# A change to a kernel

A Trainium2 kernel in raw Bass. Each change is traced through the code before it is run; then its result is given, and at the end why.

## The inputs

From the reference program:

~~~python
kernel_name = 'mk_seq_preln_d1_jaxref_r8_4cb5c0'
_drawn_inputs = setup_inputs
def setup_inputs(seed: int=0):
    np.random.seed(seed)
    _w = jnp.asarray
    def _L0_attn_setup():
        import jax, jax.numpy as jnp
        import numpy as np
        HEADS = 16
        DIM_HEAD = 64
        EPS = 1e-08
        key = jax.random.key(seed)
        ks = jax.random.split(key, 5)
        B, N, D = (2, 256, 128)
        inner = HEADS * DIM_HEAD
        return {'x': jax.random.normal(ks[0], (B, N, D), jnp.float32), 'Wq': jax.random.normal(ks[1], (D, inner), jnp.float32) * D ** (-0.5), 'Wkv': jax.random.normal(ks[2], (D, 2 * inner), jnp.float32) * D ** (-0.5), 'Wo': jax.random.normal(ks[3], (inner, D), jnp.float32) * inner ** (-0.5), 'bo': jax.random.normal(ks[4], (D,), jnp.float32) * 0.02}
    _L0_attn_in = _L0_attn_setup()
    def _L0_ffn_setup():
        import jax, jax.numpy as jnp
        import numpy as np
        E, H, I = (8, 128, 64)
        NG, TKG, TOPK = (4, 2, 4)
        SCALE = 2.5
        def _mlp(x, wg, wu, wd):
            return jax.nn.silu(x @ wg) * (x @ wu) @ wd
        key = jax.random.key(seed)
        ks = jax.random.split(key, 8)
        s = 0.02
        return {'hidden_states': jax.random.normal(ks[0], (32, 32, H), jnp.float32), 'gate_w': jax.random.normal(ks[1], (E, H), jnp.float32) * np.float32(np.sqrt(2.0 / H)), 'correction_bias': jnp.zeros((E,), jnp.float32), 'Wg': jax.random.normal(ks[2], (E, H, I), jnp.float32) * s, 'Wu': jax.random.normal(ks[3], (E, H, I), jnp.float32) * s, 'Wd': jax.random.normal(ks[4], (E, I, H), jnp.float32) * s, 'Wg_s': jax.random.normal(ks[5], (H, I), jnp.float32) * s, 'Wu_s': jax.random.normal(ks[6], (H, I), jnp.float32) * s, 'Wd_s': jax.random.normal(ks[7], (I, H), jnp.float32) * s}
    _L0_ffn_in = _L0_ffn_setup()
    _d = {'L0_attn_x': _L0_attn_in['x'], 'L0_attn_Wq': _L0_attn_in['Wq'], 'L0_attn_Wkv': _L0_attn_in['Wkv'], 'L0_attn_Wo': _L0_attn_in['Wo'], 'L0_attn_bo': _L0_attn_in['bo'], 'L0_ffn_gate_w': _L0_ffn_in['gate_w'], 'L0_ffn_correction_bias': _L0_ffn_in['correction_bias'], 'L0_ffn_Wg': _L0_ffn_in['Wg'], 'L0_ffn_Wu': _L0_ffn_in['Wu'], 'L0_ffn_Wd': _L0_ffn_in['Wd'], 'L0_ffn_Wg_s': _L0_ffn_in['Wg_s'], 'L0_ffn_Wu_s': _L0_ffn_in['Wu_s'], 'L0_ffn_Wd_s': _L0_ffn_in['Wd_s']}
    _x0 = _d['L0_attn_x']
    _d['L0_attn_x'] = jax.random.normal(jax.random.fold_in(jax.random.key(seed), 1), (4, 1024, 128), dtype=_x0.dtype)
    del _x0
    return _d
def setup_inputs(seed=0):
    import zlib
    import numpy as np
    out = dict(_drawn_inputs(seed))
    spreads = {'L0_ffn_correction_bias': (0.0, 0.8)}
    factors = {'L0_attn_bo': 2.799,
     'L0_ffn_gate_w': 8.0,
     'L0_ffn_Wg': 8.0,
     'L0_ffn_Wu': 8.0,
     'L0_ffn_Wd': 8.0,
     'L0_ffn_Wg_s': 8.0,
     'L0_ffn_Wu_s': 8.0,
     'L0_ffn_Wd_s': 8.0}
    for name, (base, spread) in spreads.items():
        noise = np.random.default_rng([zlib.crc32(name.encode()), seed]).standard_normal(out[name].shape)
        drawn = base * np.exp(spread * noise) if base else spread * noise
        out[name] = jnp.asarray(drawn.astype(out[name].dtype))
    for name, factor in factors.items():
        out[name] = (out[name] * factor).astype(out[name].dtype)
    return out
~~~

## The kernel

This version passes the check below. Parts that the changes do not touch are left out, as marked.

~~~python
from contextlib import ExitStack
import concourse.bass as bass
from concourse import mybir
from concourse.alu_op_type import AluOpType as ALU
F32 = mybir.dt.float32
F32R = mybir.dt.float32r
ACT = mybir.ActivationFunctionType
AX = mybir.AxisListType
P = 128
BANK = 512
LN_EPS = 1e-5
DEN_EPS = 1e-8
TOPK_EPS = 1e-20
ROUTED_SCALE = 2.5
TOPK, TOP_GROUPS = 4, 2
STEPS = 16
BLOCKS = STEPS // 2
FIRST_T, SECOND_T = 1, 0
# ... lines 19 to 23 left out
           7: ((3, 1, True),)}
# ... lines 25 to 31 stand in the diff
    eng.wait_ge(sem, value)
def build(nc, x, Wq, Wkv, Wo, bo, gate_wT, bias, Wg, Wu, Wd, Wg_s, Wu_s, Wd_s, out):
    B, N, D = x.shape
    INNER = Wq.shape[1]
    DH = 64
    HP = INNER // P
    PAIRS = B * HP
    TB = N // P
    TILES = B * TB
    TT = TB // 2
    E, _, I = Wg.shape
    EI = E * I
    KD = EI // P
    NG = 4
    GS = E // NG
    QSCALE = float(DH) ** -0.5
    HALF = N // 2
    GT = HALF // P
# ... lines 50 to 56 left out
    with ctx:
        def sb(name, shape, dt=F32):
            return ctx.enter_context(nc.sbuf_tensor(name, shape, dt))
        def pb(name, shape):
            return ctx.enter_context(nc.psum_tensor(name, shape, F32))
        def sem(name):
            return ctx.enter_context(nc.semaphore(name))
        ident = sb("ident", [P, P])
        later = sb("later", [P, P])
        earlier = sb("earlier", [P, E, E])
# ... lines 67 to 80 left out
        std = sb("std", [P, TILES])
        rstd = sb("rstd", [P, TILES])
# ... lines 83 to 89 left out
        q_low_swap = [sb(f"q_low_swap{i}", [P, N], F32R) for i in range(2)]
        k_high_swap = [sb(f"k_high_swap{i}", [P, HALF], F32R) for i in range(2)]
# ... lines 92 to 98 stand in the diff
        neg_max = sb("neg_max", [P, STEPS])
        exp_sum = sb("exp_sum", [P, STEPS])
        den = sb("den", [P, STEPS])
        rden = sb("rden", [P, STEPS])
        GROUPS_F = TILES // GT
        CHUNKS = KD + 1
        ffn_in = xT[:].rearrange("p (t d) -> p t d", d=D)
        ffn_T = [xT[:, g * HALF:(g + 1) * HALF] for g in range(GROUPS_F)]
        ffn_T_high = [b[:, i * HALF:(i + 1) * HALF]
                      for b in (q_high_swap[0], k_high[0], q_high_swap[1], k_high[1]) for i in range(2)]
# ... lines 109 to 113 left out
        ws_low = k_low_swap[0][:, 0:4 * I].rearrange("p (o c) -> p o c", o=2)
# ... lines 115 to 123 stand in the diff
        biased = sb("biased", [P, TB, E])
        group_score = sb("group_score", [P, TB, NG])
        tie_g, above_g = sb("tie_g", [P, TB, NG, NG]), sb("above_g", [P, TB, NG, NG])
        rank_g, keep_g = sb("rank_g", [P, TB, NG]), sb("keep_g", [P, TB, NG])
        choice = sb("choice", [P, TB, E])
        tie_e, above_e = sb("tie_e", [P, TB, E, E]), sb("above_e", [P, TB, E, E])
        rank_e = sb("rank_e", [P, TB, E])
# ... lines 131 to 137 stand in the diff
        o_ps = pb("o_ps", [P, BANK])
        m_ps = pb("m_ps", [P, BANK])
# ... lines 140 to 155 left out
        std_ready = sem("std_ready")
# ... lines 157 to 163 left out
        wide_ready = sem("wide_ready")
        swapped = sem("swapped")
        v_filled = sem("v_filled")
        v_taken = sem("v_taken")
# ... lines 168 to 170 left out
        exp_done = sem("exp_done")
# ... lines 172 to 174 left out
        t_ready = [sem("t_ready_long"), sem("t_ready_short")]
        t_taken = [sem("t_taken_long"), sem("t_taken_short")]
        pv_done = sem("pv_done")
        o_taken = sem("o_taken")
        projected = sem("projected")
# ... lines 180 to 185 stand in the diff
        w_high_ready = sem("w_high_ready")
        w_low_ready = sem("w_low_ready")
        f_logits = sem("f_logits")
        f_scores = sem("f_scores")
        g_link = sem("g_link")
        f_rtotal = sem("f_rtotal")
        f_weight = sem("f_weight")
        f_weight_T = sem("f_weight_T")
        f_weight_T_taken = sem("f_weight_T_taken")
        weight_rows_written = sem("weight_rows_written")
# ... lines 196 to 206 left out
        block = ctx.enter_context(nc.Block())
# ... lines 208 to 211 left out
        def tile_cols(t):
            return slice(t * P, (t + 1) * P)
# ... lines 214 to 233 left out
        def _(sp):
# ... lines 235 to 253 left out
            sp.dma_start(wshared[:, 0:I], Wg_s).then_inc(w_loaded, 16)
            sp.dma_start(wshared[:, I:2 * I], Wu_s).then_inc(w_loaded, 16)
            sp.dma_start(wd[:, 0:KD, :], Wd_t).then_inc(w_loaded, 16)
            sp.dma_start(wd[0:I, KD, :], Wd_s).then_inc(w_loaded, 16)
# ... lines 258 to 263 stand in the diff
                for into, part in ((q_high_swap[i], q_high[i]), (q_low_swap[i], q_low[i])):
                    swap(into, part, 0, slice(0, N), DH)
                    swap(into, part, DH, slice(0, N), 0)
                sp.wait_ge(low_ready, m * 4 - 1)
                for into, part in ((k_high_swap[i], k_high[i]), (k_low_swap[i], k_low[i])):
                    swap(into, part, 0, half(0), DH)
# ... lines 270 to 286 stand in the diff
                        sp.dma_start(expert_w[g % 2][a * I:(a + 1) * I, c, :],
                                     weight_rows[g // 2, 2 * c + a, half(g % 2)].partition_broadcast(I))\
                            .then_inc(expert_w_loaded[g % 2][c], 16)
        @block.gpsimd
        def _(pool):
# ... lines 292 to 325 left out
            def low_T(g):
                pool.wait_ge(f_T_taken, g + 1)
                nc.gpsimd.tensor_tensor(ffn_T_low[g], ffn_T[g], ffn_T_high[g].bitcast(F32),
                                        ALU.subtract).then_inc(f_T_low, 1)
            for n in range(PAIRS):
                for e in range(BLOCKS):
                    for k in (FIRST_T, SECOND_T):
                        scale(n * BLOCKS + e, k)
                    if UNITS[e][0] in "qk" and n + 1 < PAIRS:
# ... lines 335 to 342 stand in the diff
                pool.wait_ge(expert_w_loaded[g % 2][c], (g // 2 + 1) * 2 * 16)
                if c == 0:
# ... lines 345 to 356 stand in the diff
            def take_xT(b, c, bank):
                sc.wait_ge(normed_T, b * 2 + c + 1)
                nc.scalar.copy(xT[:, b * N + c * HALF:b * N + (c + 1) * HALF], bank).then_inc(xT_ready, 1)
# ... lines 360 to 379 left out
            def exps(block, k):
                s, t = 2 * block + k, tile_of(block, k)
                at_least(sc, t_ready[k], block - P_SLOTS // 2 + 1)
                sc.wait_ge(max_ready, s + 1)
                nc.scalar.activation(probs[s % P_SLOTS][:, 0:(t + 1) * P], s_ps[k][:, 0:(t + 1) * P],
                                     ACT.Exp, bias=neg_max[:, s % STEPS:s % STEPS + 1],
                                     accum_out=exp_sum[:, s % STEPS:s % STEPS + 1]).then_inc(exp_done, 1)
# ... lines 387 to 396 stand in the diff
                sc.wait_ge(filled, (m - 1) * 4 + i + 1)
                at_least(sc, low_ready, (m - 1) * 4 + i - 1)
                nc.scalar.activation(wide[i % 2][:], m_ps[:], ACT.Copy,
                                     scale=QSCALE if what == "q" else 1.0).then_inc(wide_ready, 1)
            def take_heads(n, c):
                sc.wait_ge(pv_done, n * 4 + 2 * (c + 1))
                at_least(sc, projected, (n - 1) * 2 + c + 1)
                nc.scalar.copy(heads[:, half(c)], o_ps[:]).then_inc(o_taken, 1)
            def take_unit(n, e):
# ... lines 406 to 410 left out
                if n == 0:
                    for b, c, units_bank in LATER_X.get(e, ()):
# ... lines 413 to 434 stand in the diff
                    exps(block, 1)
# ... lines 436 to 450 stand in the diff
                        sc.wait_ge(w_loaded, CONST_LOADS * 16)
# ... lines 452 to 472 stand in the diff
                nc.scalar.activation(sig[n % 4][0:rows, :], s_ps[k][0:rows, 0:HALF], ACT.Sigmoid).then_inc(f_sig, 1)
            def store(g):
                sc.wait_ge(f_result, g + 1)
                sc.dma_start(out_t[:, g * GT:(g + 1) * GT, :],
                             result[g % 2].rearrange("p (t d) -> p t d", d=D)).then_inc(stored[g % 2], 16)
# ... lines 478 to 499 stand in the diff
                store(g)
            for done in stored:
                sc.wait_ge(done, GROUPS_F // 2 * 16)
        @block.vector
        def _(dve):
            links = [0]
            def link(ins):
                links[0] += 1
                ins.then_inc(stat_link, 1)
                dve.wait_ge(stat_link, links[0])
            def spread(first, end):
                some = slice(first, end)
                me, mo = stats[:, some, 1], stats[:, some, 4]
                nc.vector.tensor_tensor(mean2[:, some], me, mo, ALU.add)
                nc.vector.tensor_tensor(diff[:, some], me, mo, ALU.subtract)
                link(nc.vector.tensor_tensor(m2[:, some], stats[:, some, 2], stats[:, some, 5], ALU.add))
                nc.vector.tensor_scalar(mean[:, some], mean2[:, some], 0.5, None, ALU.mult)
                link(nc.vector.scalar_tensor_tensor(var[:, some], diff[:, some], 0.25, diff[:, some],
                                                    ALU.mult, ALU.mult))
                link(nc.vector.scalar_tensor_tensor(var[:, some], m2[:, some], 1.0 / D, var[:, some],
                                                    ALU.mult, ALU.add))
                nc.vector.tensor_scalar(var[:, some], var[:, some], LN_EPS, None, ALU.add)\
                    .then_inc(var_ready, 1)
            def statistics(tiles):
                for t in tiles:
                    last = nc.vector.bn_stats(stats[:, t, :], stream[:, t, :])
                return last
# ... lines 527 to 578 left out
            def add(n, c):
                b = n // HP
                dve.wait_ge(projected, n * 2 + c + 1)
                dve.wait_ge(bo_added, b + 1)
                twos = slice(0, 4, 3) if c == 0 else slice(1, 3)
                dst = stream[:].rearrange("p (u t) d -> p u t d", t=4)[:, 2 * b:2 * b + 2, twos, :]
                nc.vector.tensor_tensor(dst, m_ps[:].rearrange("p (u t d) -> p u t d", u=2, t=2), dst,
                                        ALU.add).then_inc(added, 1)
            def normalise_ffn(tiles, ends):
                for tile in tiles:
                    last = nc.vector.tensor_scalar(ffn_in[:, tile, :], stream[:, tile, :], mean[:, tile:tile + 1],
                                                   rstd[:, tile:tile + 1], ALU.subtract, ALU.mult)
                if ends:
                    last.then_inc(f_normed, 1)
# ... lines 593 to 642 stand in the diff
                    if n == 0:
                        for b, c, _ in LATER_X.get(e, ()):
# ... lines 645 to 651 left out
                    row_max(block, 1)
# ... lines 653 to 673 stand in the diff
                        high = ws_high.bitcast(F32)
                        nc.vector.tensor_tensor(ws_low[:, 0, :], wshared[:], high[:, 0, :], ALU.subtract)
# ... lines 676 to 694 stand in the diff
                some = sig[n % 4][0:rows, :]
                dve.wait_ge(f_sig, n + 1)
                nc.vector.tensor_tensor(some, s_ps[k][0:rows, 0:HALF], some, ALU.mult).then_inc(f_silu, 1)
# ... lines 698 to 709 left out
            last_b = TILES - TB
            for g in range(GROUPS_F):
                for c in range(CHUNKS):
                    activate(g, c)
# ... lines 714 to 741 stand in the diff
        def _(pe):
# ... lines 743 to 780 left out
            def project(n, c):
                pe.wait_ge(o_taken, n * 2 + c + 1)
                in_columns(m_ps, heads[:, half(c)], wo[:, n % HP, :]).then_inc(projected, 1)
# ... lines 784 to 800 left out
            def transposes(block, k):
# ... lines 802 to 809 left out
                for j in range(tile_of(block, k) + 1):
                    for r in range(2):
                        rows = slice(r * DH, (r + 1) * DH)
                        last = nc.tensor.transpose(turned[:, r, j * DH:(j + 1) * DH],
                                                   probs[slot][rows, tile_cols(j)], ident[rows, rows])
                last.then_inc(t_ready[k], 1)
            def values(group, second):
# ... lines 817 to 823 stand in the diff
                    pe.wait_ge(v_taken, n * 2 + 2)
# ... lines 825 to 841 left out
            def turn(g, bank):
                pe.wait_ge(f_normed, g + 1)
                for j in range(GT):
                    last = nc.tensor.transpose(bank[:, tile_cols(j)], ffn_in[:, g * GT + j, :], ident[:])
                last.then_inc(f_T, 1)
            def logits(b, bank):
                for t in range(TB):
                    last = nc.tensor.matmul(bank[:, t * E:(t + 1) * E],
# ... lines 850 to 858 stand in the diff
                    elif n > 0:
                        pe.wait_ge(xT_ready, 2 * B)
                if (what, c) in (("q", 1), ("k", 1)) and fills:
                    pe.wait_ge(wide_ready, n * 4 + PARTS.index((what, c)))
# ... lines 863 to 869 left out
                if what == "v" and fills:
                    if c == 0:
                        pe.wait_ge(wide_ready, n * 4 + 4)
                    else:
                        pe.wait_ge(v_taken, n * 2 + 3)
                    fill_v(n + 1, c)
                if what == "project" and n > 0:
                    if fills and c == 0:
# ... lines 878 to 904 stand in the diff
                            pe.wait_ge(wide_ready, 2)
                        elif units_bank:
                            pe.wait_ge(v_taken, 4)
# ... lines 908 to 918 left out
            for n in range(PAIRS):
                for e in range(BLOCKS):
# ... lines 921 to 927 left out
                    if block == 0:
                        fill_v_first(1, first_bank["v", 1])
# ... lines 930 to 960 stand in the diff
                return nc.tensor.matmul(out_, high, ffn_T_low[g], start=False, stop=True)
            def step(g, c):
                n, k = g * CHUNKS + c, (g * CHUNKS + c) % 2
                at_least(pe, f_act, n - 1)
                if c == 0:
                    pe.wait_ge(f_T_low, g + 1)
                for o, done in ((0, f_gates), (1, f_up)):
                    if c == KD:
                        high, low = ws_high[:, o, :], ws_low[:, o, :]
                    else:
                        some = slice(o * EI + c * P, o * EI + (c + 1) * P)
                        high, low = w_high[:, some], w_low[:, some]
                    wide_products(s_ps[k][:, half(o)], high, low, g).then_inc(done, 1)
            def down(g, j):
                bank = down_ps[g % 2]
                if j == 0:
# ... lines 977 to 980 left out
                    elif g == 1:
                        pe.wait_ge(added, 2 * PAIRS)
                    at_least(pe, f_result, g - 1)
                for c in range(CHUNKS):
# ... lines 985 to 1021 stand in the diff
# ... lines 1022 to 1041 left out
~~~

## The check

Each version is built for the chip and then run in the instruction-level simulator with its race detector on. The run must end, and the outputs must be finite and agree with the reference within bounds. A version can fail by a data race, a semaphore race, a deadlock, NaN or inf, wrong values, a read of memory that it has not written, or a refusal by the build. The simulator fills memory that was never written with NaN and refuses most reads of bytes that still belong to an earlier tile.

## Change 1, to the kernel above

~~~diff
--- before.py
+++ after.py
@@ -25,7 +25,26 @@
 PARTS = (("q", 0), ("q", 1), ("k", 0), ("k", 1))
 FIRST_PARTS = (("k", 0), ("k swap", 0), ("q", 1), ("q swap", 1), ("q", 0), ("q swap", 0), ("k", 1))
 MASKED = -3.0e38
-LAST_UNITS = {0: ("turn", 0), 1: ("turn", 1), 3: ("logits", 0), 4: ("turn", 2), 5: ("turn", 3), 6: ("logits", 1)}
+ROWS_AFTER = (24, 26, 31)
+HIGH_T = (0, 1, 3, 4)
+EXTRAS = {(19, 3): ("turn", 0), (19, 6): ("turn", 1), (20, 1): ("logits", 0), (20, 3): ("turn", 2),
+          (20, 5): ("turn", 3), (20, 6): ("logits", 1), (22, 2): ("weights", 0), (24, 1): ("weights", 1),
+          (26, 6): ("turn", 4), (27, 1): ("turn", 5), (27, 3): ("logits", 2), (29, 3): ("weights", 2)}
+STATISTICS = {(17, 0): range(0, 3), (17, 1): range(3, 6), (17, 3): range(6, 9), (17, 4): range(9, 12),
+              (17, 5): range(12, 14), (17, 6): range(14, 16), (25, 0): range(16, 18), (25, 1): range(18, 20),
+              (25, 3): range(20, 22), (25, 4): range(22, 24)}
+NORMALISED = {(19, 0): range(0, 2), (19, 1): range(2, 4), (19, 3): range(4, 6), (19, 4): range(6, 8),
+              (19, 5): range(8, 10), (19, 6): range(10, 12), (20, 0): range(12, 14), (20, 1): range(14, 16),
+              (26, 3): range(16, 18), (26, 4): range(18, 20), (26, 5): range(20, 22), (26, 6): range(22, 24)}
+FREE_BLOCKS = (0, 1, 3, 4, 5, 6)
+ROUTE_FROM = ((20, 3), (22, 1), (27, 4))
+ROUTE_PARTS = 11
+ROUTED = {}
+for _b, (_n, _e) in enumerate(ROUTE_FROM):
+    _first = _n * len(FREE_BLOCKS) + FREE_BLOCKS.index(_e)
+    for _i in range(ROUTE_PARTS):
+        _n, _k = divmod(_first + _i, len(FREE_BLOCKS))
+        ROUTED[_n, FREE_BLOCKS[_k]] = (_b, _i)
 def at_least(eng, sem, value):
     if isinstance(value, int) and value <= 0:
         return
@@ -92,7 +111,7 @@
         k_low_swap = [sb(f"k_low_swap{i}", [P, HALF], F32R) for i in range(2)]
         v = [sb(f"v{i}", [P, TB, P]) for i in range(2)]
         probs = [sb(f"probs{i}", [P, N]) for i in range(P_SLOTS)]
-        probsT = [sb(f"probsT{i}", [P, TB + 1, 2, P]) for i in range(3)]
+        probsT = [sb(f"probsT{i}", [P, TB + 1, 2, P]) for i in range(2)]
         wide = [sb(f"wide{i}", [P, HALF]) for i in range(2)]
         heads = sb("heads", [P, N])
         normed = heads[:].rearrange("p (t d) -> p t d", d=D)
@@ -115,9 +134,9 @@
         sig = [b[:, i * HALF:(i + 1) * HALF] for b in (probs[5], heads) for i in range(2)]
         actT = [[b[:, i * HALF:(i + 1) * HALF] for b in (probs[3 * p], probs[3 * p + 1]) for i in range(2)]
                 + [probs[2][:, p * HALF:(p + 1) * HALF]] for p in range(2)]
-        expert_w = [probsT[i][:].rearrange("p j h q -> p (j h q)")[:, 0:KD * HALF]
-                    .rearrange("p (c q) -> p c q", c=KD) for i in (2, 0)]
-        weight_T = [sb(f"weight_T{i}", [E, N]) for i in range(2)]
+        expert_w = [sb("expert_w", [P, KD, HALF])[:],
+                    probsT[0][:].rearrange("p j h q -> p (j h q)")[:, 0:KD * HALF].rearrange("p (c q) -> p c q", c=KD)]
+        weight_T = [sb(f"weight_T{i}", [E * TB, P]) for i in range(2)]
         weight_rows = nc.dram_tensor("weight_rows", [B, E, N], F32)
         result = [wqk[:, 1, i * GT * D:(i + 1) * GT * D] for i in range(2)]
         scores = [sb(f"scores{i}", [P, TB, E]) for i in range(2)]
@@ -131,7 +150,7 @@
         picked = sb("picked", [P, TB, E])
         total = sb("total", [P, TB])
         rtotal = sb("rtotal", [P, TB])
-        weight = [sb(f"weight{i}", [P, TB, E]) for i in range(2)]
+        weight = [sb(f"weight{i}", [P, E, TB]) for i in range(2)]
         s_ps = [pb(f"s_ps{i}", [P, N]) for i in range(2)]
         turned = pb("turned", [P, 2, BANK])
         t_ps = [turned[:, i, :] for i in range(2)]
@@ -180,6 +199,7 @@
         added = sem("added")
         f_normed = sem("f_normed")
         f_T = sem("f_T")
+        f_T_wide = sem("f_T_wide")
         f_T_taken = sem("f_T_taken")
         f_T_low = sem("f_T_low")
         w_wide_loaded = sem("w_wide_loaded")
@@ -258,6 +278,10 @@
             def swap(into, part, rows, cols, others):
                 sp.dma_start(into[rows:rows + DH, 0:cols.stop - cols.start].bitcast(F32),
                              part[others:others + DH, cols].bitcast(F32)).then_inc(swapped, 16)
+            def write_rows(b):
+                sp.wait_ge(f_weight_T_taken, b + 1)
+                sp.dma_start(weight_rows[b].rearrange("e (t p) -> (e t) p", p=P),
+                             weight_T[b % 2][:]).then_inc(weight_rows_written, 16)
             for m in range(1, PAIRS):
                 i = m % 2
                 sp.wait_ge(low_ready, m * 4 - 2)
@@ -270,17 +294,19 @@
                 sp.wait_ge(low_ready, m * 4)
                 for into, part in ((k_high_swap[i], k_high[i]), (k_low_swap[i], k_low[i])):
                     swap(into, part, DH, half(1), 0)
+                if m in ROWS_AFTER:
+                    write_rows(ROWS_AFTER.index(m))
             sp.wait_ge(filled, PAIRS * 4 - 4)
             for c, w in ((0, Wg), (1, Wu)):
                 sp.dma_start(w_wide[:, c * EI:(c + 1) * EI].rearrange("h (e i) -> h e i", e=E),
                              w.rearrange("e h i -> h e i")).then_inc(w_wide_loaded, 16)
             for g in range(GROUPS_F):
+                if g == 6:
+                    write_rows(3)
                 if g % 2 == 0:
-                    sp.wait_ge(f_weight_T_taken, g // 2 + 1)
-                    sp.dma_start(weight_rows[g // 2], weight_T[g // 2 % 2][:]).then_inc(weight_rows_written, 16)
-                    sp.wait_ge(weight_rows_written, (g // 2 + 1) * 16)
-                if g < 2:
-                    sp.wait_ge(pv_done, PAIRS * 4 - 2 + g)
+                    sp.wait_ge(weight_rows_written, (g // 2 + 1) * 16 if g == 6 else 3 * 16)
+                if g == 1:
+                    sp.wait_ge(pv_done, PAIRS * 4 - 1)
                 for c in range(KD):
                     at_least(sp, f_weighed, (g - 2) * KD + c + 1 if g >= 2 else 0)
                     for a in range(2):
@@ -335,8 +361,8 @@
                         split(n + 1, *UNITS[e])
                     if n == 0 and e in (2, 4, 7):
                         add_bo((2, 4, 7).index(e) + 1)
-                    if n == PAIRS - 1 and LAST_UNITS.get(e, ("",))[0] == "turn":
-                        low_T(LAST_UNITS[e][1])
+                    if n == PAIRS - 1 and e in HIGH_T:
+                        low_T(HIGH_T.index(e))
             def weigh(g, c):
                 n = g * CHUNKS + c
                 pool.wait_ge(f_act, n + 1)
@@ -345,12 +371,14 @@
                     at_least(pool, f_down, (g - 1) * GT)
                 nc.gpsimd.tensor_tensor(actT[g % 2][c], sig[n % 4], expert_w[g % 2][:, c, :],
                                         ALU.mult).then_inc(f_weighed, 1)
+            for all_turned in t_ready:
+                pool.wait_ge(all_turned, PAIRS * BLOCKS)
             for g in range(GROUPS_F):
                 for c in range(KD):
                     weigh(g, c)
-                    if (g, c) in ((0, 1), (0, 3)):
+                    if (g, c) in ((1, 1), (1, 3)):
                         low_T(4 + c // 2)
-                    if (g, c) in ((2, 1), (2, 3)):
+                    if (g, c) in ((3, 1), (3, 3)):
                         low_T(6 + c // 2)
         @block.scalar
         def _(sc):
@@ -387,10 +415,10 @@
             def take_T(block, k):
                 group, t = block // 2, tile_of(block, k)
                 row = GROUPS[group % 4][0] + 1 if k == 0 else 0
-                at_least(sc, pv_done, group - 2)
+                at_least(sc, pv_done, group - 1)
                 sc.wait_ge(t_ready[k], block + 1)
                 nc.scalar.copy(
-                    probsT[group % 3][:, row:row + t + 1, block % 2, :].rearrange("p j (r q) -> p r j q", r=2),
+                    probsT[group % 2][:, row:row + t + 1, block % 2, :].rearrange("p j (r q) -> p r j q", r=2),
                     turned[:, :, 0:(t + 1) * DH].rearrange("p r (j q) -> p r j q", q=DH)).then_inc(t_taken[k], 1)
             def take_wide(m, what, c):
                 i = PARTS.index((what, c))
@@ -413,22 +441,38 @@
                         take_xT(b, c, m_ps[:] if units_bank else o_ps[:])
             def take_turned(g, bank):
                 sc.wait_ge(f_T, g + 1)
-                nc.scalar.copy(ffn_T[g], bank)
-                nc.scalar.copy(ffn_T_high[g], bank).then_inc(f_T_taken, 1)
+                nc.scalar.copy(ffn_T[g], bank).then_inc(f_T_wide, 1)
+            def take_high(g):
+                sc.wait_ge(f_T_wide, g + 1)
+                nc.scalar.copy(ffn_T_high[g], ffn_T[g]).then_inc(f_T_taken, 1)
             def take_logits(b, bank):
                 sc.wait_ge(f_logits, b + 1)
                 at_least(sc, f_weight, b - 1)
                 into, logits = scores[b % 2][:].rearrange("p t e -> p (t e)"), bank[:, 0:TB * E]
-                if b < 2:
+                if b < 3:
                     nc.scalar.activation(into, logits, ACT.Exp, scale=-1.0).then_inc(f_scores, 1)
                 else:
                     nc.scalar.activation(into, logits, ACT.Sigmoid).then_inc(f_scores, 1)
             def deviations(first, end, spreads):
                 sc.wait_ge(var_ready, spreads)
                 nc.scalar.activation(std[:, first:end], var[:, first:end], ACT.Sqrt).then_inc(std_ready, 1)
+            def take_weights(b, rows):
+                sc.wait_ge(f_weight_T, b + 1)
+                at_least(sc, weight_rows_written, (b - 1) * 16)
+                nc.scalar.copy(weight_T[b % 2][:], rows).then_inc(f_weight_T_taken, 1)
+            def take_extra(n, e):
+                kind, i = EXTRAS[n, e]
+                if kind == "turn":
+                    take_turned(i, m_ps[:])
+                elif kind == "logits":
+                    take_logits(i, m_ps)
+                else:
+                    take_weights(i, m_ps[0:E * TB, 0:P])
             for n in range(PAIRS):
                 for e in range(BLOCKS):
                     block = n * BLOCKS + e
+                    if (n, e) in EXTRAS:
+                        take_extra(n, e)
                     if block >= 2:
                         take_T(block - 2, SECOND_T)
                     exps(block, 0)
@@ -436,15 +480,16 @@
                     if block >= 1:
                         take_T(block - 1, FIRST_T)
                     take_unit(n, e)
-                    if n == PAIRS - 1 and e in LAST_UNITS:
-                        kind, i = LAST_UNITS[e]
-                        (take_turned if kind == "turn" else take_logits)(i, m_ps[:])
+                    if n == PAIRS - 1 and e in HIGH_T:
+                        take_high(HIGH_T.index(e))
                     if e == 7:
                         take_heads(n, 0)
                     elif n > 0 and e == 3:
                         take_heads(n - 1, 1)
-                    if n == PAIRS - 3 and e == 2:
-                        deviations(0, TILES - TB, 3)
+                    if (n, e) == (18, 2):
+                        deviations(0, 2 * TB, 3)
+                    if (n, e) == (26, 0):
+                        deviations(2 * TB, 3 * TB, 4)
                     if n == PAIRS - 1 and e == 2:
                         sc.wait_ge(w_wide_loaded, 2 * 16)
                         nc.scalar.copy(w_high[:], w_wide)
@@ -452,21 +497,16 @@
                         nc.scalar.copy(ws_high[:, 0, :], wshared[:])
                         nc.scalar.copy(ws_high[:, 1, 0:I], wshared[:, I:2 * I])
                         nc.scalar.copy(ws_high[:, 1, I:2 * I], wshared[:, 0:I]).then_inc(w_high_ready, 1)
-            def take_weights(b, rows):
-                sc.wait_ge(f_weight_T, b + 1)
-                at_least(sc, weight_rows_written, (b - 1) * 16)
-                nc.scalar.copy(weight_T[b % 2][:], rows).then_inc(f_weight_T_taken, 1)
-            turned_rows = turned[0:E, :, :].rearrange("e r q -> e (r q)")
             end = PAIRS * BLOCKS
             take_T(end - 2, SECOND_T)
-            take_weights(0, s_ps[0][0:E, :])
             take_T(end - 1, FIRST_T)
             take_T(end - 1, SECOND_T)
-            take_heads(PAIRS - 1, 1)
             def sigmoid(g, c):
                 n, k = g * CHUNKS + c, (g * CHUNKS + c) % 2
                 rows = I if c == KD else P
                 sc.wait_ge(f_gates, n + 1)
+                if n in (2, 3):
+                    sc.wait_ge(projected, PAIRS * 2 - 3 + n)
                 at_least(sc, f_act, n - 3)
                 if n >= 4:
                     sc.wait_ge(f_weighed, weighed_by(n - 4))
@@ -478,22 +518,20 @@
             for g in range(GROUPS_F):
                 for c in range(CHUNKS):
                     sigmoid(g, c)
-                    if (g, c) in ((0, 2), (0, 3)):
-                        take_turned(2 + c, turned[:, c % 2, :])
+                    if (g, c) == (0, 0):
+                        take_heads(PAIRS - 1, 1)
+                    if (g, c) in ((0, 3), (0, 4)):
+                        take_high(1 + c)
                     if (g, c) == (0, 4):
-                        take_logits(2, turned[:, 0, :])
-                    if (g, c) == (1, 0):
-                        take_weights(1, turned_rows)
-                    if (g, c) == (1, 1):
-                        deviations(TILES - TB, TILES, 4)
+                        deviations(TILES - TB, TILES, 5)
+                    if (g, c) in ((1, 3), (1, 4)):
+                        take_turned(3 + c, turned[:, c % 2, :])
+                    if (g, c) == (2, 0):
+                        take_logits(3, turned[:, 0, :])
                     if (g, c) in ((2, 2), (2, 3)):
-                        take_turned(4 + c, turned[:, c % 2, :])
-                    if (g, c) == (2, 4):
-                        take_logits(3, turned[:, 0, :])
-                    if (g, c) == (3, 0):
-                        take_weights(2, turned_rows)
-                    if (g, c) == (4, 2):
-                        take_weights(3, turned_rows)
+                        take_high(4 + c)
+                    if (g, c) == (5, 0):
+                        take_weights(3, turned[0:E * TB, 0, 0:P])
                     if g >= 2 and c == 2:
                         store(g - 2)
             for g in (GROUPS_F - 2, GROUPS_F - 1):
@@ -593,50 +631,61 @@
             def then(b, step, ins):
                 ins.then_inc(g_link, 1)
                 dve.wait_ge(g_link, b * ROUTE_LINKS + step)
-            def compare(b, step, values, n, tie, above, lower):
-                other = values.unsqueeze(2).to_broadcast([P, TB, n, n])
-                own = values.unsqueeze(3).to_broadcast([P, TB, n, n])
-                nc.vector.tensor_tensor(above[:], other, own, ALU.is_gt)
-                then(b, step, nc.vector.tensor_tensor(tie[:], other, own, ALU.is_equal))
-                then(b, step + 1, nc.vector.tensor_tensor(
-                    tie[:], tie[:], lower.unsqueeze(1).to_broadcast([P, TB, n, n]), ALU.mult))
-            def rank(b, step, tie, above, rank_):
-                then(b, step, nc.vector.tensor_tensor(above[:], above[:], tie[:], ALU.add))
-                then(b, step + 1, nc.vector.tensor_reduce(rank_[:], above[:], AX.X, ALU.add))
+            def others(values, n):
+                return values.unsqueeze(2).to_broadcast([P, TB, n, n])
+            def own(values, n):
+                return values.unsqueeze(3).to_broadcast([P, TB, n, n])
             ROUTE_LINKS = 15
             by_group = biased[:].rearrange("p t (g s) -> p t g s", s=GS)
+            def route_sigmoid(b):
+                dve.wait_ge(f_scores, b + 1)
+                if b < 3:
+                    link(nc.vector.tensor_scalar(scores[b % 2][:], scores[b % 2][:], 1.0, None, ALU.add))
+                    link(nc.vector.reciprocal(scores[b % 2][:], scores[b % 2][:]))
             def route_groups(b):
-                dve.wait_ge(f_scores, b + 1)
-                if b < 2:
-                    link(nc.vector.tensor_scalar(scores[b][:], scores[b][:], 1.0, None, ALU.add))
-                    link(nc.vector.reciprocal(scores[b][:], scores[b][:]))
                 then(b, 1, nc.vector.tensor_tensor(
                     biased[:], scores[b % 2][:], bias_all[:].unsqueeze(1).to_broadcast([P, TB, E]), ALU.add))
                 then(b, 2, nc.vector.tensor_tensor(group_score[:], by_group[:, :, :, 0],
                                                    by_group[:, :, :, 1], ALU.add))
-                compare(b, 3, group_score[:], NG, tie_g, above_g, earlier[:, 0:NG, 0:NG])
-                rank(b, 5, tie_g, above_g, rank_g)
-            def route_experts(b):
+                nc.vector.tensor_tensor(above_g[:], others(group_score[:], NG), own(group_score[:], NG), ALU.is_gt)
+            def route_group_ties(b):
+                then(b, 3, nc.vector.tensor_tensor(tie_g[:], others(group_score[:], NG), own(group_score[:], NG),
+                                                   ALU.is_equal))
+                then(b, 4, nc.vector.tensor_tensor(
+                    tie_g[:], tie_g[:], earlier[:, 0:NG, 0:NG].unsqueeze(1).to_broadcast([P, TB, NG, NG]), ALU.mult))
+                then(b, 5, nc.vector.tensor_tensor(above_g[:], above_g[:], tie_g[:], ALU.add))
+            def route_choice(b):
+                then(b, 6, nc.vector.tensor_reduce(rank_g[:], above_g[:], AX.X, ALU.add))
                 then(b, 7, nc.vector.tensor_scalar(keep_g[:], rank_g[:], float(TOP_GROUPS), None,
                                                    ALU.is_lt))
                 then(b, 8, nc.vector.tensor_tensor(
                     choice[:].rearrange("p t (g s) -> p t g s", s=GS), by_group,
                     keep_g[:].unsqueeze(3).to_broadcast([P, TB, NG, GS]), ALU.mult))
-                compare(b, 9, choice[:], E, tie_e, above_e, earlier[:])
+            def route_above(b):
+                nc.vector.tensor_tensor(above_e[:], others(choice[:], E), own(choice[:], E), ALU.is_gt)
+            def route_ties(b):
+                then(b, 9, nc.vector.tensor_tensor(tie_e[:], others(choice[:], E), own(choice[:], E), ALU.is_equal))
+            def route_earlier(b):
+                then(b, 10, nc.vector.tensor_tensor(
+                    tie_e[:], tie_e[:], earlier[:].unsqueeze(1).to_broadcast([P, TB, E, E]), ALU.mult))
+            def route_ahead(b):
+                then(b, 11, nc.vector.tensor_tensor(above_e[:], above_e[:], tie_e[:], ALU.add))
             def route_ranks(b):
-                rank(b, 11, tie_e, above_e, rank_e)
-            def route_weights(b):
+                then(b, 12, nc.vector.tensor_reduce(rank_e[:], above_e[:], AX.X, ALU.add))
+            def route_total(b):
                 then(b, 13, nc.vector.scalar_tensor_tensor(picked[:], rank_e[:], float(TOPK),
                                                            scores[b % 2][:], ALU.is_lt, ALU.mult))
                 then(b, 14, nc.vector.tensor_reduce(total[:], picked[:], AX.X, ALU.add))
                 then(b, 15, nc.vector.tensor_scalar(total[:], total[:], TOPK_EPS, None, ALU.add))
+            def route_weights(b):
                 nc.vector.reciprocal(rtotal[:], total[:]).then_inc(f_rtotal, 1)
                 dve.wait_ge(f_rtotal, b + 1)
                 at_least(dve, f_weight_T, b - 1)
-                nc.vector.scalar_tensor_tensor(weight[b % 2][:], picked[:], ROUTED_SCALE,
+                nc.vector.scalar_tensor_tensor(weight[b % 2][:].rearrange("p e t -> p t e"), picked[:], ROUTED_SCALE,
                                                rtotal[:].unsqueeze(2).to_broadcast([P, TB, E]),
                                                ALU.mult, ALU.mult).then_inc(f_weight, 1)
-            route = (route_groups, route_experts, route_ranks, route_weights)
+            route = (route_sigmoid, route_groups, route_group_ties, route_choice, route_above, route_ties,
+                     route_earlier, route_ahead, route_ranks, route_total, route_weights)
             for n in range(PAIRS):
                 for e in range(BLOCKS):
                     block = n * BLOCKS + e
@@ -653,21 +702,28 @@
                     mask(block, 1)
                     if UNITS[e][0] == "project" and n > 0:
                         add(n - 1, UNITS[e][1])
-                    if n == PAIRS - 4 and e < 6:
+                    if (n, e) in STATISTICS:
                         if e == 0:
-                            dve.wait_ge(added, 3 * HP * 2)
-                        stats_done = statistics(range(4 * e, 4 * e + 4))
-                        if e == 5:
+                            dve.wait_ge(added, (n - 1) * 2)
+                        stats_done = statistics(STATISTICS[n, e])
+                        if (n, e) in ((17, 6), (25, 4)):
                             link(stats_done)
-                    if n == PAIRS - 3 and e == 0:
-                        spread(0, TILES - TB)
-                    if n == PAIRS - 3 and e == 5:
+                    if (n, e) == (18, 0):
+                        spread(0, 2 * TB)
+                    if (n, e) == (25, 5):
+                        spread(2 * TB, 3 * TB)
+                    if (n, e) == (18, 5):
                         dve.wait_ge(std_ready, 3)
-                        link(nc.vector.reciprocal(rstd[:, 0:TILES - TB], std[:, 0:TILES - TB]))
-                    if n == PAIRS - 2:
-                        normalise_ffn(range(2 * e, 2 * e + 2), e % 2 == 1)
-                    if n == PAIRS - 1 and e < 4:
-                        normalise_ffn(range(2 * TB + 2 * e, 2 * TB + 2 * e + 2), e % 2 == 1)
+                        link(nc.vector.reciprocal(rstd[:, 0:2 * TB], std[:, 0:2 * TB]))
+                    if (n, e) == (26, 1):
+                        dve.wait_ge(std_ready, 4)
+                        link(nc.vector.reciprocal(rstd[:, 2 * TB:3 * TB], std[:, 2 * TB:3 * TB]))
+                    if (n, e) in NORMALISED:
+                        tiles = NORMALISED[n, e]
+                        normalise_ffn(tiles, tiles.stop % GT == 0)
+                    if (n, e) in ROUTED:
+                        b, i = ROUTED[n, e]
+                        route[i](b)
                     if n == PAIRS - 1 and e == 3:
                         dve.wait_ge(w_high_ready, 1)
                         nc.vector.tensor_tensor(w_low[:], w_wide, w_high[:].bitcast(F32), ALU.subtract)
@@ -676,19 +732,12 @@
                         nc.vector.tensor_tensor(ws_low[:, 1, 0:I], wshared[:, I:2 * I], high[:, 1, 0:I], ALU.subtract)
                         nc.vector.tensor_tensor(ws_low[:, 1, I:2 * I], wshared[:, 0:I], high[:, 1, I:2 * I],
                                                 ALU.subtract).then_inc(w_low_ready, 1)
-                    if n == PAIRS - 1 and e >= 4:
-                        route[e - 4](0)
             denominators(PAIRS * BLOCKS - 1)
             invert(PAIRS * BLOCKS - 1)
-            route_groups(1)
-            route_experts(1)
             add(PAIRS - 1, 0)
-            route_ranks(1)
-            route_weights(1)
             for all_turned in t_ready:
                 dve.wait_ge(all_turned, PAIRS * BLOCKS)
             nc.vector.memset(probs[2][I:P, :], 0.0).then_inc(f_padded, 1)
-            add(PAIRS - 1, 1)
             def activate(g, c):
                 n, k = g * CHUNKS + c, (g * CHUNKS + c) % 2
                 rows = I if c == KD else P
@@ -714,28 +763,21 @@
                     if g >= 2 and c == 0:
                         finish(g - 2)
                     if (g, c) == (0, 0):
+                        add(PAIRS - 1, 1)
+                    if (g, c) == (0, 1):
                         dve.wait_ge(added, 2 * PAIRS)
                         statistics(range(last_b, last_b + 4))
-                    if (g, c) == (0, 1):
+                    if (g, c) == (0, 2):
                         link(statistics(range(last_b + 4, TILES)))
-                    if (g, c) == (0, 2):
+                    if (g, c) == (0, 3):
                         spread(last_b, TILES)
                     if (g, c) == (1, 0):
-                        route_groups(2)
-                    if (g, c) == (1, 1):
-                        route_experts(2)
-                    if (g, c) == (1, 2):
-                        dve.wait_ge(std_ready, 4)
+                        dve.wait_ge(std_ready, 5)
                         link(nc.vector.reciprocal(rstd[:, last_b:TILES], std[:, last_b:TILES]))
-                        route_ranks(2)
-                    if (g, c) == (1, 3):
-                        normalise_ffn(range(last_b, last_b + 4), True)
-                    if (g, c) == (1, 4):
-                        normalise_ffn(range(last_b + 4, TILES), True)
-                    if (g, c) == (2, 0):
-                        route_weights(2)
-                    if g == 3 and c < 4:
-                        route[c](3)
+                    if (g, c) in ((1, 1), (1, 2)):
+                        normalise_ffn(range(last_b + 4 * c - 4, last_b + 4 * c), True)
+                    if 2 <= g < 5 and c > 0 and (g - 2) * KD + c - 1 < ROUTE_PARTS:
+                        route[(g - 2) * KD + c - 1](3)
             for g in (GROUPS_F - 2, GROUPS_F - 1):
                 finish(g)
         @block.tensor
@@ -817,7 +859,7 @@
                 n, g = divmod(group, 4)
                 (short, _), (a, b) = GROUPS[g], PLACES[g]
                 every, some = products(g), (slice(middle(g), None) if second else slice(0, middle(g)))
-                buf = probsT[group % 3]
+                buf = probsT[group % 2]
                 if not second:
                     for taken in t_taken:
                         pe.wait_ge(taken, 2 * group + 2)
@@ -850,9 +892,31 @@
                                             xT[:, (b * TB + t) * P:(b * TB + t + 1) * P], wgate[:],
                                             start=True, stop=True)
                 last.then_inc(f_logits, 1)
+            def turn_weights(b, rows):
+                pe.wait_ge(f_weight, b + 1)
+                nc.tensor.transpose(rows, weight[b % 2][:].rearrange("p e t -> p (e t)"), ident[:])\
+                    .then_inc(f_weight_T, 1)
+            def extra(n, e):
+                if e in (0, 3):
+                    pe.wait_ge(added, 2 * n - 2 + e // 3)
+                elif e in (6, 7):
+                    pe.wait_ge(v_taken, n * 2 + e - 3)
+                else:
+                    pe.wait_ge(wide_ready, n * 4 + {1: 1, 2: 2, 4: 3, 5: 4}[e])
+                kind, i = EXTRAS[n, e]
+                if kind == "turn":
+                    turn(i, m_ps)
+                elif kind == "logits":
+                    pe.wait_ge(f_T_wide, 2 * i + 2)
+                    logits(i, m_ps)
+                else:
+                    turn_weights(i, m_ps[0:E * TB, 0:P])
             def unit(n, e):
                 what, c = UNITS[e]
                 fills = n + 1 < PAIRS
+                if (n, e) in EXTRAS:
+                    kind, i = EXTRAS[n, e]
+                    pe.wait_ge({"turn": f_T_wide, "logits": f_scores, "weights": f_weight_T_taken}[kind], i + 1)
                 if (what, c) == ("q", 0) and fills:
                     if n > 1:
                         pe.wait_ge(added, 2 * n - 2)
@@ -878,27 +942,9 @@
                         pe.wait_ge(wide_ready, n * 4 + 2)
                     elif fills:
                         pe.wait_ge(v_taken, n * 2 + 4)
-                    elif c == 0:
-                        pe.wait_ge(f_T_taken, 2)
                     else:
-                        pe.wait_ge(f_scores, 2)
+                        pe.wait_ge(added, 2 * n - 2 + c)
                     project(n - 1, c)
-                if not fills and e in LAST_UNITS:
-                    if e == 0:
-                        pe.wait_ge(added, 2 * n - 2)
-                    elif e == 1:
-                        pe.wait_ge(f_T_taken, 1)
-                    elif e == 3:
-                        pe.wait_ge(added, 2 * n - 1)
-                        pe.wait_ge(f_T_taken, 2)
-                    elif e == 4:
-                        pe.wait_ge(f_scores, 1)
-                    elif e == 5:
-                        pe.wait_ge(f_T_taken, 3)
-                    else:
-                        pe.wait_ge(f_T_taken, 4)
-                    kind, i = LAST_UNITS[e]
-                    (turn if kind == "turn" else logits)(i, m_ps)
                 if n == 0:
                     for b, c, units_bank in LATER_X.get(e, ()):
                         if units_bank and e == 2:
@@ -930,31 +976,13 @@
                         pe.wait_ge(first_low, len(FIRST_PARTS))
                         pe.wait_ge(rest_w_loaded, REST_W * 16)
                         pe.wait_ge(v_taken, 1)
+                    if (n, e) in EXTRAS:
+                        extra(n, e)
                     if block >= 2:
                         transposes(block - 2, SECOND_T)
                     unit(n, e)
                     if block >= 4:
                         values((block - 4) // 2, block % 2 == 1)
-            def turn_weights(b, rows):
-                pe.wait_ge(f_weight, b + 1)
-                for t in range(TB):
-                    last = nc.tensor.transpose(rows[:, tile_cols(t)], weight[b % 2][:, t, :], ident[:])
-                last.then_inc(f_weight_T, 1)
-            turned_rows = turned[0:E, :, :].rearrange("e r q -> e (r q)")
-            end = PAIRS * BLOCKS
-            for block in (end, end + 1):
-                for k in (FIRST_T, SECOND_T):
-                    transposes(block - 2, k)
-                if block == end:
-                    pe.wait_ge(exp_done, PAIRS * STEPS - 1)
-                    turn_weights(0, s_ps[0][0:E, :])
-                values((block - 4) // 2, block % 2 == 1)
-            pe.wait_ge(added, 2 * PAIRS - 2)
-            project(PAIRS - 1, 0)
-            values(PAIRS * 4 - 1, False)
-            values(PAIRS * 4 - 1, True)
-            pe.wait_ge(added, 2 * PAIRS - 1)
-            project(PAIRS - 1, 1)
             def wide_products(out_, high, low, g):
                 nc.tensor.matmul(out_, high, ffn_T_high[g], start=True, stop=False)
                 nc.tensor.matmul(out_, low, ffn_T_high[g], start=False, stop=False)
@@ -985,37 +1013,40 @@
                     last = nc.tensor.matmul(bank[:, tile_cols(j)], actT[g % 2][c][:, tile_cols(j)], wd[:, c, :],
                                             start=(c == 0), stop=(c == CHUNKS - 1))
                 last.then_inc(f_down, 1)
+            end = PAIRS * BLOCKS
+            transposes(end - 2, FIRST_T)
+            values(PAIRS * 4 - 2, False)
+            transposes(end - 2, SECOND_T)
+            pe.wait_ge(added, 2 * PAIRS - 2)
+            project(PAIRS - 1, 0)
+            transposes(end - 1, FIRST_T)
+            values(PAIRS * 4 - 2, True)
+            transposes(end - 1, SECOND_T)
+            pe.wait_ge(exp_done, PAIRS * STEPS - 1)
+            pe.wait_ge(w_low_ready, 1)
+            step(0, 0)
+            values(PAIRS * 4 - 1, False)
+            values(PAIRS * 4 - 1, True)
+            pe.wait_ge(exp_done, PAIRS * STEPS)
+            step(0, 1)
+            pe.wait_ge(added, 2 * PAIRS - 1)
+            project(PAIRS - 1, 1)
             for taken in t_taken:
                 pe.wait_ge(taken, PAIRS * BLOCKS)
-            pe.wait_ge(f_weight_T_taken, 1)
-            pe.wait_ge(exp_done, PAIRS * STEPS)
-            pe.wait_ge(w_low_ready, 1)
             for g in range(GROUPS_F):
                 for c in range(CHUNKS):
-                    step(g, c)
+                    if (g, c) not in ((0, 0), (0, 1)):
+                        step(g, c)
                     if g > 0 and c > 0:
                         down(g - 1, c - 1)
-                    if (g, c) in ((0, 1), (0, 2)):
-                        pe.wait_ge(f_weight_T_taken, 1)
-                        turn(3 + c, turned[:, (1 + c) % 2, :])
-                    if (g, c) == (0, 3):
-                        pe.wait_ge(f_T_taken, 6)
-                        logits(2, turned[:, 0, :])
-                    if (g, c) == (0, 4):
-                        pe.wait_ge(f_scores, 3)
-                        turn_weights(1, turned_rows)
-                    if (g, c) in ((2, 1), (2, 2)):
-                        pe.wait_ge(f_weight_T_taken, 2)
-                        turn(5 + c, turned[:, (1 + c) % 2, :])
-                    if (g, c) == (2, 3):
-                        pe.wait_ge(f_T_taken, 8)
+                    if (g, c) in ((1, 2), (1, 3)):
+                        turn(4 + c, turned[:, (1 + c) % 2, :])
+                    if (g, c) == (1, 4):
+                        pe.wait_ge(f_T_wide, 8)
                         logits(3, turned[:, 0, :])
-                    if (g, c) == (2, 4):
+                    if (g, c) == (4, 4):
                         pe.wait_ge(f_scores, 4)
-                        turn_weights(2, turned_rows)
-                    if (g, c) == (4, 1):
-                        pe.wait_ge(f_weight_T_taken, 3)
-                        turn_weights(3, turned_rows)
+                        turn_weights(3, turned[0:E * TB, 0, 0:P])
             for j in range(GT):
                 down(GROUPS_F - 1, j)
 _INS = ["L0_attn_x", "L0_attn_Wq", "L0_attn_Wkv", "L0_attn_Wo", "L0_attn_bo", "L0_ffn_gate_w",
~~~

### Trace

1. Hunks, in order.
- Tables `EXTRAS`, `STATISTICS`, `NORMALISED`, `ROUTED` place the FFN preparation of batches 0 to 2 inside the attention pairs.
- `probsT` goes from 3 to 2 buffers; `expert_w[0]` becomes its own tensor; `weight_T` becomes [64,128]; `weight` becomes [P,E,TB].
- Semaphore `f_T_wide` is new.
- SP: `write_rows` at m=24, 26, 31 and at g=6.
- Pool: `low_T` moved, `t_ready` waits added.
- ACT: `take_extra`, `take_high`, moved deviations, tail reordered.
- DVE: routing in 11 parts.
- PE: `extra`, tail reordered, `step(0,0)` and `step(0,1)` early.

2. Sizes. B=4, N=1024, HP=8, PAIRS=32, TB=8, E=8, KD=4, CHUNKS=5, GROUPS_F=8. `probsT` loses 9·2·128·4 = 9216 B, `expert_w` adds 4·512·4 = 8192 B, and each `weight_T` falls from 4096 to 512 B. SBUF use shrinks.

3. Shapes. `weight` read as "p (e t)" is [128,64]; its transpose is [64,128] in `m_ps[0:64, 0:128]`, one bank. `weight_rows[b]` as "(e t) p" has the same 64 by 128 order. The operands agree.

4. `probsT` with two slots. Does `take_T` overwrite a slot still read? Group g waits `pv_done` ≥ g-1, so group g-2 is finished. Last trip: blocks 254 and 255 are group 127, slot 1, and wait for 126, which is group 125 done. For `expert_w[1]` = `probsT[0]`, the last user is group 126, and SP waits `PAIRS * 4 - 1` = 127. Closed by those two lines.

5. `m_ps` in `extra`. At e=3 the previous unit is project(n-1,0), and 2n-2+1 = 2n-1 adds are required. At e=0 it is project(n-2,1), with 2n-2. At e=1, 2, 4, 5 the count is `wide_ready` 4n+1 to 4n+4; at e=6 `v_taken` 2n+3. Each is the consumer of unit e-1. `unit` then waits on `f_T_wide`, `f_scores` or `f_weight_T_taken` before it reuses the bank.

6. Normalise, turn and logits counts. Tiles 0 to 3 end at (19,1), turn 0 is at (19,3); 4 to 7 at (19,4), turn 1 at (19,6); 8 to 11 at (19,6), turn 2 at (20,3); 12 to 15 at (20,1), turn 3 at (20,5). Tiles 16 to 19 end at (26,4), turn 4 is at (26,6); 20 to 23 at (26,6), turn 5 at (27,1). Logits i wait `f_T_wide` 2i+2. Batch 2's `xT` is last used for fills by pair 22, so overwriting it in pair 26 is late enough. Statistics at (17,0) wait 32 adds, which is pairs 0 to 15; at (25,0) 48. `std_ready` and `var_ready` run 3, 4, 5 on both sides.

7. `ROUTED`. Batch 0 starts at 20·6+2 = 122 and ends at 132 = (22,0), before weights 0 at (22,2). Batch 1 runs 133 to 143 = (23,6), before (24,1). Batch 2 runs 165 to 175 = (29,1), before (29,3). `then` steps go 1 to 15 without a gap, and `ROUTE_LINKS = 15`. Batch 3 ends with index 10 at DVE (4,3); PE turns it at (4,4); ACT takes it at (5,0).

8. PE tail: can it deadlock? `values(126, False)` needs `t_taken` 254, which ACT reaches in blocks 254 and 255, and follows `transposes(end - 2, FIRST_T)`, which lets ACT go on to `take_heads(31, 0)`. `step(0,0)` waits `exp_done` 511, and s=510 is the last exp on `s_ps[0]`. ACT runs `sigmoid(0,0)` and then `take_heads(31,1)`, for which PE runs `values(127)` after `step(0,0)`. `project(31,1)` follows. No cycle. `sig` 2 and 3 alias `heads`: the waits are `projected` 63 and 64, the two projections that read the halves. The opening waits of `transposes` stand in left-out lines.

9. End turns. Turn 6 uses bank (1+2)%2 = 1, read at ACT (1,3) as 3%2 = 1. Turn 7 uses bank 0, read at (1,4). Logits 3 wait `f_T_wide` 8 before reusing bank 0. `take_high` goes 0 to 3, then 4 and 5 at (0,3) and (0,4), then 6 and 7; `low_T` follows the same order.

10. `weight_rows_written`. Before the change SP waited `(g // 2 + 1) * 16` right after each row write, so at most one such DMA was in flight. Now `write_rows(b)` only waits `f_weight_T_taken` ≥ b+1, starts the DMA and increments by 16; no wait on the completion follows. Write 0 is issued at m=24 and write 1 at m=26. Between them SP waits only on `low_ready` and on `f_weight_T_taken` 2. Does anything there depend on write 0 having landed? `take_weights(1)` calls `at_least(sc, weight_rows_written, 0)`, which returns without a wait. The `low_ready` counts come from the q and k splitting. The first SP wait on the semaphore is the 48 at g=0, after pair 31. So no wait on `weight_rows_written` itself orders write 0's completion before write 1's issue.

11. The wait that meets them. At (29,3) ACT runs `take_weights(2)`: `at_least(sc, weight_rows_written, (2 - 1) * 16)`, then overwrites `weight_T[0]`, the source of write 0. By then both writes may be out, and unless something else orders them, 16 could be reached by write 0, by write 1, or by a mixture of their per-engine increments. The Trainium skill's DMA page says completion is not FIFO per issuing engine and that two in-flight DMAs sharing a semaphore can satisfy a threshold meant for the first; it asks for one semaphore per in-flight slot. Being on one SP queue therefore does not close this. In time write 0 is some five pairs older, so the values would be right, but no wait on `weight_rows_written` between the two writes states it.

12. The other waits on that semaphore. 48 at g=0 is the sum of all three writes issued so far, and 64 at g=6 the sum of four: both unambiguous. `take_weights(3)` wants 32, but ACT has passed `sigmoid` with n=25, which waits on `f_weighed`, hence on `expert_w_loaded`, hence on SP's 48. Only the wait for 16 is left in doubt here. `stored` is kept as two semaphores by parity, which avoids the same shape there.

13. Weighing. Sizes, banks, counts and tail order hold. The place in doubt is `weight_rows_written` ≥ 16 in `take_weights(2)`, which the increments of two DMAs could meet if nothing else orders them. It is present in program structure on every schedule, and comes before any other doubt. The forecast is a semaphore race, with the remaining chance that the detector takes SP's row writes as ordered.

Verdict before the run: it fails with a semaphore race (chance of passing: 36 in 100).

### Result

The version passed the check. It also gave the right result on a Trainium2 chip.

## Why change 1 passed

A near version deadlocked:

~~~text
DeadlockException: Deadlock detected!
simulate(): machine quiescent with 24 timeline(s) still parked — deadlock:
  core 0 I-1507: parked on SemWait { wait: SyncWait { sync_type: semaphore, id: 132, ant_name: Some("rden_ready"), wait_mode: sem_ge_imm, wait_value: Some(162), wait_reg: None }, receive_overhead_ns: 35 }
  core 0 I-18290: parked on SemWait { wait: SyncWait { sync_type: semaphore, id: 123, ant_name: Some("wide_ready"), wait_mode: sem_ge_imm, wait_value: Some(82), wait_reg: None }, receive_overhead_ns: 12 }
[cut]
~~~

From that version to this one:

~~~diff
--- before.py
+++ after.py
@@ -903,5 +903,5 @@
                     pe.wait_ge(v_taken, n * 2 + e - 3)
                 else:
-                    pe.wait_ge(wide_ready, n * 4 + (1, 2, 2, 2, 3, 4)[e])
+                    pe.wait_ge(wide_ready, n * 4 + {1: 1, 2: 2, 4: 3, 5: 4}[e])
                 kind, i = EXTRAS[n, e]
                 if kind == "turn":
~~~

The narrowest place is the new wait in `extra`. PE is in order, and `extra(n, e)` stands before `unit(n, e)`, so it may wait only for what earlier units lead to. In pair n the units fill pair n+1; each q or k fill gives one `wide_ready` from ACT. `unit` itself waits `n * 4 + PARTS.index((what, c))` before ("q", 1), that is 4n+1, so the fill of ("q", 1) produces 4n+2. The line `{1: 1, 2: 2, 4: 3, 5: 4}[e]` asks for 4n+1 at e=1.

The near version indexed `(1, 2, 2, 2, 3, 4)[e]`, which gives 2 at e=1. The first e=1 entry of `EXTRAS` is (20, 1): 20·4+2 = 82, exactly the printed wait on `wide_ready`. The 82nd increment comes from a fill that PE issues after that wait, so PE waits on itself. The wait on `rden_ready` 162 is likely downstream. For e=2, 4 and 5 both versions give 2, 3 and 4.

The rule comes from the code and the message. `weight_rows_written` is not reported by the checker, and the chip gave the right result; no printed line shows why the checker accepts it.

The trace in hindsight. Step 13 went wrong, on the ground that step 11 laid. Step 11 took `at_least(sc, weight_rows_written, (b - 1) * 16)` in `take_weights(2)` as a wait whose 16 the increments of two row writes could meet, and step 13 forecast a report of it, as present "on every schedule". Step 13 took the checker to treat two writes started by one SP stream as unordered, and named the contrary only as a remaining chance. The printed code does not settle that. The DMA page's warning about two DMAs in flight on one semaphore still stands for the chip where no wait orders the first one's completion before the second one's issue; here step 11 itself counts about five pairs between write 0 and the wait, and the passing version has these row writes unchanged.

Step 5 had the deciding counts right, 4n+1 to 4n+4, but only as protection of `m_ps`. It did not ask whether each value can be reached before `unit(n, e)` runs, which is where the near version hung. The counts of steps 6 and 7 hold on recount.

To carry over. When a wait is inserted ahead of a unit on an in-order engine, compute its value for each entry of the table and check that no increment it needs comes from that unit or a later one. A DMA semaphore shared by two DMAs in flight, with a wait for less than their sum, is a chip hazard by the skill page, but a shared semaphore is not by itself a sure report of this checker.
